# A change to a kernel

A Trainium2 kernel in Tile. Each change is traced through the code before it is run; then its result is given, and at the end why.

## The inputs

The reference program's inputs, by name, type and shape:

~~~text
L0_attn_x: float32 [1, 2048, 512]
L0_attn_w_qkv: float32 [512, 1536]
L0_attn_w_out: float32 [512, 512]
L0_attn_q_gain: float32 [16]
L0_ffn_gate_w: float32 [512, 8]
L0_ffn_w_gate: float32 [8, 512, 352]
L0_ffn_w_up: float32 [8, 512, 352]
L0_ffn_w_down: float32 [8, 352, 512]
L0_ffn_sw_gate: float32 [512, 704]
L0_ffn_sw_up: float32 [512, 704]
L0_ffn_sw_down: float32 [704, 512]
~~~

## The kernel

This version passes the check below. Parts that the changes do not touch are left out, as marked.

~~~python
from contextlib import ExitStack
import numpy as np
import concourse.bass as bass
import concourse.tile as tile
from concourse import mybir
from concourse.masks import make_causal_mask, make_identity
from concourse._compat import with_exitstack
F32 = mybir.dt.float32
AF = mybir.ActivationFunctionType
ALU = mybir.AluOpType
AX = mybir.AxisListType
PSUM = bass.MemoryType.PSUM
P = 128
S = 2048
DM = 512
NH = 16
HD = 32
NC = DM // P
QB = 512
NB = S // QB
NT = S // P
TPB = QB // P
NE = 8
HE = 352
EPS_QK = 1e-6
EPS_LN = 1e-5
MASKED = -1e30
GAIN_MAX = 40.0
def rope_table():
    half = HD // 2
    inv_freq = np.float32(10000.0) ** (-np.arange(half, dtype=np.float32) / np.float32(half))
    theta = np.arange(S, dtype=np.float32)[:, None] * inv_freq[None, :]
# ... lines 33 to 39 stand in the diff
        tc.tile_pool(name="fconst", bufs=1) as fc,
        tc.tile_pool(name="f1", bufs=1) as f1,
        tc.tile_pool(name="f2", bufs=2) as f2,
        tc.tile_pool(name="f3", bufs=3) as f3,
        tc.tile_pool(name="fps_s", bufs=2, space=PSUM) as ps_s,
        tc.tile_pool(name="fps_av", bufs=1, space=PSUM) as ps_av,
        tc.tile_pool(name="fps_m", bufs=3, space=PSUM) as ps_m,
    ):
        ones = fc.tile([P, 32], F32, name="ones")
        nc.gpsimd.memset(ones, 1.0)
        KV, Q, PR = 7, 4, 3
        taken = [0]
        def carve(n, c):
            taken[0] += n
            return mem[:, taken[0] - n : taken[0]].rearrange("p (c m) -> p c m", c=c)
        k_at = [carve(QB, TPB) for _ in range(KV)]
        v_at = [carve(QB, TPB) for _ in range(KV)]
        q_at = [carve(QB, 1)[:, 0, :] for _ in range(Q)]
        qk_at = [carve(2 * QB, TPB) for _ in range(2)]
        pr_at = [carve(4 * QB, 4) for _ in range(PR)]
# ... lines 60 to 74 stand in the diff
        def later(k, what):
            due.setdefault(now[0] + k, []).append(what)
        def x_transposed(t):
            def step():
                pst = psum(f"fps_xT{t}")
                for c in range(NC):
                    nc.tensor.transpose(pst[:, c * P : (c + 1) * P], xs[t][:, c * P : (c + 1) * P], ident)
                nc.scalar.copy(xT[:, t, :], pst)
            return [step]
        def qkv(u, tl):
            g, b = divmod(u, NB)
            t = b * TPB + tl
            ps = []
            def part(cs):
                if not ps:
                    ps.append(psum(f"fps_qkv{u}_{tl}")[:, 0 : 3 * P].rearrange("p (s m) -> p s m", s=3))
                for c in cs:
                    nc.tensor.matmul(
                        ps[0],
# ... lines 94 to 100 left out
            def second():
                part((2, 3))
                nc.scalar.copy(qk_at[u % 2][:, tl, :].rearrange("p (s m) -> p s m", s=2), ps[0][:, 0:2, :])
                nc.scalar.copy(v_at[u % KV][:, tl, :], ps[0][:, 2, :])
                if tl == TPB - 1:
                    norm_rope(u)
            return [first, second]
        def norm_rope(u):
# ... lines 109 to 112 left out
            rn = small.tile([P, 2 * NH], F32, tag="rn", name=f"frn{u}")
            rn4 = rn.rearrange("p (t s h) -> p t s h", t=TPB, s=2)
            half = HD // 2
            rot = qk.rearrange("p t (a d) -> p t a d", d=2 * HD)
            t1, t2 = rot[:, :, :, 0:half], rot[:, :, :, half:HD]
            tiles = rope_sb[:, b * TPB : (b + 1) * TPB, :]
            cos = tiles[:, :, 0:half].unsqueeze(2).to_broadcast([P, TPB, 4, half])
            sin = tiles[:, :, half:HD].unsqueeze(2).to_broadcast([P, TPB, 4, half])
# ... lines 121 to 126 left out
            seed = []
            def roots():
                seed.append(inv_sqrt_seed(nc, small, rn, EPS_QK, f"frn{u}"))
            def scale():
                inv_sqrt_step(nc, small, rn, rn, EPS_QK, seed[0], f"frn{u}")
# ... lines 132 to 153 left out
            for what, k in zip(steps, (0, 0, 1, 1, 2, 2) if u < NB else (1, 2, 3, 4, 5, 6)):
                later(k, what)
            for s in range(2):
                shorts.append((now[0] + (3 if u < NB else 8), qk_transposed(u, s), u))
        ready = set()
        EARLY = 2
        def qk_transposed(u, s):
            def step():
                psr = psum(f"fps_qkT{u}_{s}")
                for tl in range(TPB):
                    nc.tensor.transpose(
                        psr[:, tl * P : (tl + 1) * P], qk_at[u % 2][:, tl, s * P : (s + 1) * P], ident
# ... lines 166 to 177 left out
        def project(t):
            ps = []
            def part(gs):
                if not ps:
                    ps.append(psum(f"fps_o{t}"))
                for g in gs:
                    nc.tensor.matmul(
                        ps[0], xs[t][:, g * P : (g + 1) * P], wo_sb[:, g, :], start=(g == 0), stop=(g == NC - 1)
                    )
            def first():
                part((0, 1))
            def second():
                part((2, 3))
                r = res.pop(t)
                nc.vector.tensor_tensor(r, ps[0], r, ALU.add)
                stats = small.tile([P, 6], F32, tag="ln_stats", name=f"fstats{t}")
                nc.vector.bn_stats(stats, r)
# ... lines 195 to 210 stand in the diff
                psx = psum(f"fps_x1T{t}")
                for c in range(NC):
                    nc.tensor.transpose(psx[:, c * P : (c + 1) * P], xs[t][:, c * P : (c + 1) * P], ident)
                x1T = x1T_at[t]
                nc.scalar.copy(x1T, psx)
                x1T_done(t, x1T)
                if t % TPB == TPB - 1:
                    shorts.insert(0, (now[0] + 1, gates(t // TPB), None))
            return step
        def gates(b):
            def back(by_e):
                def step():
                    pl = psum(f"fps_logits{b}")[:, 0:P]
# ... lines 224 to 228 left out
            def step():
                pg = psum(f"fps_gate{b}")[:, 0:P]
                for c in range(NC):
                    for i in range(TPB):
                        nc.tensor.matmul(
                            pg[32 * i : 32 * i + 32, :],
# ... lines 235 to 239 left out
                by_e = f2.tile([P, QB], F32, tag="y", name=f"fby_e{b}")[:, 0:P]
                nc.scalar.copy(by_e, pg)
                shorts.insert(0, (now[0] + 1, back(by_e), None))
            return step
        units = [(g, b, kt) for g in range(NC) for b in range(NB) for kt in range(TPB * (b + 1))]
        NU = len(units)
# ... lines 246 to 249 left out
        def offset(n):
            g, b, kt = units[n]
            return max(0, kt * P - b * QB)
        pss = {}
        def scores(n):
# ... lines 255 to 257 left out
            pss[n] = [ps_s.tile([P, 2, QB], F32, tag="s", name=f"fps_s{n}_{j}") for j in range(2)]
# ... lines 259 to 280 left out
        def sums(n):
# ... lines 282 to 286 left out
            if kt == 1:
                accs[g, b] = (
                    f2.tile([P, 3, QB], F32, tag="acc3", name=f"facc3_{g}_{b}"),
                    f2.tile([P, 1, QB], F32, tag="acc1", name=f"facc1_{g}_{b}"),
# ... lines 291 to 298 left out
        def values(n):
# ... lines 300 to 302 left out
            if kt == 0:
                avs[g, b] = ps_av.tile([P, QB], F32, tag="av", name=f"fps_av{g}_{b}")
# ... lines 305 to 309 left out
                    start=(kt == 0),
                    stop=(kt == TPB * b + TPB - 1),
                )
            if kt == TPB * b + TPB - 1:
                y = f2.tile([P, QB], F32, tag="y", name=f"fy{g}_{b}")
                nc.scalar.copy(y, avs.pop((g, b)))
                shorts.insert(0, (now[0] + 1, normalize(g, b, y), None))
        def normalize(g, b, y):
            def step():
                pm = psum(f"fps_sum{g}_{b}")
                for i in range(4):
                    acc = accs[g, b][i // 3]
# ... lines 322 to 336 stand in the diff
                        fetch(0)
                        fetch(1)
                    queue.extend((None, project(b * TPB + tl)) for tl in range(TPB))
            return step
        x1T_at = [x1T_kept[:, t * DM : (t + 1) * DM] for t in range(NT // 2)]
        passing = [a.rearrange("p t m -> p (t m)")[:, i : i + DM] for i in (0, DM) for a in qk_at]
        x1T_at += [passing[t % 4] for t in range(NT // 2, NT)]
        queue, shorts, read = [], [], []
        running = []
        def may_start(u, n):
            if u is None:
                return True
            old = u - KV
            return (u < 2 or (u - 2, 1) in ready) and (old < 0 or n - 2 > last_of[old // NB * NB + NB - 1])
        def long_step(n):
            if not running:
                if not queue or not may_start(queue[0][0], n):
                    return False
                running.extend(queue.pop(0)[1])
            running.pop(0)()
            if not running and not read and (not queue or queue[0][0] is None):
                read.append(n)
                x_is_read()
            return True
# ... lines 361 to 367 left out
        with tc.manual_schedule():
            tiles = [(u, tl) for u in range(NB) for tl in range(TPB)]
# ... lines 370 to 372 left out
                for step in qkv(*tiles[i]):
                    step()
            for i in range(2):
                x_transposed(i)[0]()
            for i in range(EARLY * TPB):
                now[0] = i - EARLY * TPB
                tile_step(i)
                for what in due.pop(now[0], []):
                    what()
                for _ in range(2):
                    short_step(now[0])
            scores_idle[0] = False
# ... lines 385 to 390 stand in the diff
                scores_idle[0] = n >= NU
                if n < NU:
                    g, b, kt = units[n]
                    if kt == 0:
                        assert {(g * NB + b, 0)} <= ready, (n, g, b)
                    if kt == b * TPB:
                        assert {(g * NB + b, 1)} <= ready, (n, g, b)
                    scores(n)
                    exps(n, 0)
                    exps(n, 1)
                    causal(n)
                if 0 <= n - 1 < NU:
                    sums(n - 1)
                if n < NT - EARLY * TPB:
# ... lines 405 to 418 stand in the diff
I32 = mybir.dt.int32
BF16 = mybir.dt.bfloat16
def load_expert(nc, dst, g_src, u_src, d_src):
    n = NC * HE
    full = HE // P
    nc.sync.dma_start(dst[:, 0:n].rearrange("p (c h) -> p c h", c=NC), g_src.rearrange("(c p) h -> p c h", p=P))
    nc.sync.dma_start(dst[:, n : 2 * n].rearrange("p (c h) -> p c h", c=NC), u_src.rearrange("(c p) h -> p c h", p=P))
    d = dst[:, 2 * n :].rearrange("p (c m) -> p c m", c=3)
    nc.sync.dma_start(d[:, 0:full, :], d_src[0 : full * P, :].rearrange("(c p) m -> p c m", p=P))
    nc.sync.dma_start(d[0 : HE - full * P, full, :], d_src[full * P : HE, :])
def inv_sqrt(nc, pool, dst, src, eps, name):
    n = src.shape[-1]
    y = pool.tile([P, n], F32, tag=f"is_y{n}", name=f"{name}_y")
    w = pool.tile([P, n], F32, tag=f"is_w{n}", name=f"{name}_w")
    nc.vector.tensor_scalar(src, src, eps, None, ALU.add)
    nc.vector.tensor_scalar(y.bitcast(I32), src.bitcast(I32), -0.5, float(0x5F3759DF), ALU.mult, ALU.add)
    for i in range(3):
        nc.vector.tensor_tensor(w, src, y, ALU.mult)
        nc.vector.scalar_tensor_tensor(w, w, -0.5, y, ALU.mult, ALU.mult)
        nc.vector.scalar_tensor_tensor(dst if i == 2 else y, w, 1.5, y, ALU.add, ALU.mult)
def inv_sqrt_seed(nc, pool, src, eps, name):
    n = src.shape[-1]
    y = pool.tile([P, n], F32, tag=f"is_y{n}", name=f"{name}_y")
    nc.scalar.activation(y, src, AF.Ln, bias=eps)
    nc.scalar.activation(y, y, AF.Exp, scale=-0.5)
    return y
def inv_sqrt_step(nc, pool, dst, src, eps, y, name):
    n = src.shape[-1]
    w = pool.tile([P, n], F32, tag=f"is_w{n}", name=f"{name}_w")
    nc.vector.scalar_tensor_tensor(w, src, eps, y, ALU.add, ALU.mult)
    nc.vector.scalar_tensor_tensor(w, w, -0.5, y, ALU.mult, ALU.mult)
    nc.vector.scalar_tensor_tensor(dst, w, 1.5, y, ALU.add, ALU.mult)
def shared_parts(shared):
    full = 2 * HE // P * P
    cut = lambda lo, n, c: shared[:, lo : lo + n].rearrange("p (c h) -> p c h", c=c)
    n = NC * full
    return cut(0, n, NC), cut(n, n, NC), cut(2 * n, NC * P, NC), cut(2 * n + NC * P, (full // P + 1) * DM, full // P + 1)
def load_shared_expert(nc, shared, sw_gate, sw_up, sw_down):
    wg, wu, wm, wd = shared_parts(shared)
    full = 2 * HE // P * P
    half = P // 2
    by_chunk = lambda a: a.rearrange("(c p) h -> p c h", p=P)
    nc.sync.dma_start(wg, by_chunk(sw_gate[:, 0:full]))
    nc.sync.dma_start(wu, by_chunk(sw_up[:, 0:full]))
    nc.sync.dma_start(wm[:, :, 0:half], by_chunk(sw_gate[:, full:]))
    nc.sync.dma_start(wm[:, :, half:], by_chunk(sw_up[:, full:]))
# ... lines 465 to 470 stand in the diff
        for t in range(NT):
            pst = ps_gl.tile([P, DM], F32, tag="x", name=f"ps_glT{t}")
            for c in range(NC):
                nc.tensor.transpose(pst[:, c * P : (c + 1) * P], xs[t][:, c * P : (c + 1) * P], ident)
            x1T = x1T_place(t)
            nc.scalar.copy(x1T, pst)
            x1T_done(t, x1T)
            pg = ps_gl.tile([P, NE], F32, tag="g", name=f"ps_gl{t}")
            for c in range(NC):
                nc.tensor.matmul(pg, x1T[:, c * P : (c + 1) * P], gw[:, c, 0:NE], start=(c == 0), stop=(c == NC - 1))
            nc.vector.tensor_copy(logits[:, t, :], pg)
def sparse_moe(tc, big, shared, xs, ident, logits, w_gate, w_up, w_down, x1d, x1Td, x1T_kept, yd, accd, out):
    nc = tc.nc
    NHC = (HE + P - 1) // P
    widths = [min(P, HE - c * P) for c in range(NHC)]
    with (
        tc.tile_pool(name="mconst", bufs=1) as mc,
        tc.tile_pool(name="m1", bufs=1) as m1,
        tc.tile_pool(name="m2", bufs=2) as m2,
        tc.tile_pool(name="m4", bufs=4) as m4,
        tc.tile_pool(name="m5", bufs=5) as m5,
        tc.tile_pool(name="ps_x", bufs=1, space=PSUM) as ps_x,
        tc.tile_pool(name="ps_gu", bufs=2, space=PSUM) as ps_gu,
        tc.tile_pool(name="ps_h", bufs=1, space=PSUM) as ps_h,
        tc.tile_pool(name="ps_d", bufs=2, space=PSUM) as ps_d,
    ):
        ones = mc.tile([P, P], F32, name="mones")
        nc.gpsimd.memset(ones, 1.0)
        lent_early = big[:, 5 * EW + NT // 2 * DM : 6 * EW]
        before = big[:, 3 * EW + 2 * NT * NTILES :][:, 0:P]
        nc.gpsimd.affine_select(before, ones, [[1, P]], ALU.is_gt, 0.0, base=0, channel_multiplier=-1)
# ... lines 502 to 508 left out
        after = 3 * EW + 2 * NT * NTILES
        places_i = big[:, after + P : after + 2 * P].bitcast(I32)
        nc.gpsimd.iota(places_i, [[1, P]], base=0, channel_multiplier=0)
        places = lent_early[:, 0:P]
        nc.vector.tensor_copy(places, places_i)
        row_i = m1.tile([P, 1], I32, name="row_i")
        nc.gpsimd.iota(row_i, [[0, 1]], base=0, channel_multiplier=1)
        row = mc.tile([P, 1], F32, name="row_number")
        nc.vector.tensor_copy(row, row_i)
        tile_no = places[:, 0:NT]
        at_place = big[:, 4 * EW : 4 * EW + NT * P].bitcast(BF16).rearrange("p (k t m) -> p k t m", k=2, t=NT)
        at_tile = big[:, 3 * EW : 3 * EW + 2 * NT * NTILES].bitcast(BF16)
        at_tile = at_tile.rearrange("p (k t d i) -> p k t d i", k=2, t=NT, d=2)
        rows_of = mc.tile([P, NTILES], I32, name="rows_of")
        taken = [(NE - 1) * EW]
# ... lines 524 to 534 stand in the diff
            stats = m2.tile([P, 6], F32, tag="ln_stats", name=f"stats{name}")
            nc.vector.bn_stats(stats, src)
            mv = m2.tile([P, 2], F32, tag="ln_mv", name=f"mv{name}")
            nc.vector.bn_aggr(mv, stats)
            rstd = m2.tile([P, 1], F32, tag="ln_rstd", name=f"rstd{name}")
            inv_sqrt(nc, m2, rstd, mv[:, 1:2], EPS_LN, f"ln{name}")
            nc.vector.tensor_scalar(dst, src, mv[:, 0:1], rstd, ALU.subtract, ALU.mult)
        def by_expert(name):
            return lent(NT * NE).rearrange("p (t e) -> p t e", t=NT)
        sc = by_expert("sc")
        def wide(a):
            return a.unsqueeze(2).to_broadcast([P, NT, NE])
        def reduced(src, op, name):
# ... lines 548 to 553 left out
        nc.vector.reciprocal(rsum, reduced(sc, ALU.add, "lsum"))
# ... lines 555 to 560 left out
        for k in range(2):
# ... lines 562 to 568 left out
            hots.append(hot)
            tops.append(top)
# ... lines 571 to 585 left out
        slot, start = (lent(2 * NT).rearrange("p (k t) -> p k t", k=2) for _ in range(2))
        def place():
# ... lines 588 to 629 left out
            nc.vector.tensor_scalar(table, expert, float(EW), None, ALU.mult)
        def place_choice(k):
            for t in range(0, NT, TPB):
                few = slice(t, t + TPB)
                nc.vector.tensor_tensor(
                    at_place[:, k, few, :],
                    slot[:, k, few].unsqueeze(2).to_broadcast([P, TPB, P]),
                    places.unsqueeze(1).to_broadcast([P, TPB, P]),
                    ALU.is_equal,
                )
            low, high = at_tile[:, k, :, 0, :], at_tile[:, k, :, 1, :]
            full = [P, NT, NTILES]
            nc.vector.tensor_tensor(
                low, start[:, k, :].unsqueeze(2).to_broadcast(full), tile_starts.unsqueeze(1).to_broadcast(full), ALU.is_equal
            )
            nc.gpsimd.tensor_tensor(high, low, tile_no.unsqueeze(2).to_broadcast(full), ALU.mult)
            nc.vector.tensor_scalar(low, low, row, None, ALU.mult)
        def locate():
            pl = ps_x.tile([P, 2 * NTILES], F32, tag="x", name="ps_rows_of")
            for k in range(2):
                for t in range(NT):
                    nc.tensor.matmul(
                        pl,
                        at_place[:, k, t, :],
                        at_tile[:, k, t, :, :].rearrange("p d i -> p (d i)"),
                        start=(k == 0 and t == 0),
                        stop=(k == 1 and t == NT - 1),
                    )
            tiles_of = lent(NTILES)
            nc.vector.tensor_scalar(tiles_of, pl[:, NTILES:], float(P), None, ALU.mult)
            nc.vector.tensor_tensor(rows_of, pl[:, 0:NTILES], tiles_of, ALU.add)
        def load_routed(e):
# ... lines 662 to 668 stand in the diff
                a = x1T_kept[:, b * BT * DM : (b + 1) * BT * DM]
            else:
                n = b - NBL // 2
                a = spare[:, 0 : BT * DM] if n == 0 else big[:, (n - 1) * BT * DM : n * BT * DM]
            return a
        def read_block(b):
# ... lines 675 to 713 stand in the diff
            for tl, pd in enumerate(pds):
                for j in range(CH - 1):
                    nc.tensor.matmul(
                        pd, hid[:, j, tl * P : (tl + 1) * P], wd[:, j, :], start=(j == 0), stop=False
                    )
            for tl, pd in enumerate(pds):
                rows = slice(tl * P // 2, (tl + 1) * P // 2)
                nc.tensor.matmul(
                    pd, hid[rows, CH - 1, tl * P : (tl + 1) * P], wd[rows, CH - 1, :], start=False, stop=True
                )
            for tl, pd in enumerate(pds):
                done(b * BT + tl, pd)
        DIRECT = 2 * BT
        def row_of(t):
            if t < DIRECT:
                held[t] = xs[t]
            else:
                held[t] = m5.tile([P, DM], F32, tag="row", name=f"x1_{t}")
                nc.sync.dma_start(held[t], x1d[t * P : (t + 1) * P, :])
        def first_done(t, pd):
            x1 = held.pop(t)
# ... lines 735 to 744 left out
        def transposed(i):
            src = fetched.pop(i)
# ... lines 747 to 749 left out
            xT = m2.tile([P, NC, P], F32, tag="xT", name=f"xT{i}")
            nc.any.tensor_copy(xT, pst)
            return xT
        def hidden_transposed(i, h):
# ... lines 754 to 756 left out
            hT = m2.tile([P, NHC, P], F32, tag="hT", name=f"hT{i}")
# ... lines 758 to 760 left out
        def down(i, hT, at_e):
            pd = ps_d.tile([P, DM], F32, tag="d", name=f"ps_dr{i}")
            for c, w in enumerate(widths):
                nc.tensor.matmul(
                    pd,
                    hT[:w, c, :],
                    big[:w, bass.ds(at_e + (2 * NC * HE + c * DM), DM)],
# ... lines 768 to 773 left out
        def with_experts(t, acc):
            for k in range(2):
                y = m4.tile([P, DM], F32, tag="y", name=f"y{k}_{t}")
# ... lines 777 to 783 left out
        def read_rows(b):
            for t in range(b * BT, (b + 1) * BT):
                row_of(t)
            for t in range(b * BT - HALF, (b + 1) * BT - HALF):
                held[t] = m5.tile([P, DM], F32, tag="row", name=f"old{t}")
                nc.sync.dma_start(held[t], accd[t * P : (t + 1) * P, :])
        def early_rows(t):
            with_experts(t, held[t])
        def old_rows(t):
            acc = held.pop(t)
            with_experts(t, acc)
            finish(t, acc)
        def second_done(t, pd):
            acc = held.pop(t)
            nc.vector.tensor_tensor(acc, pd, acc, ALU.add)
# ... lines 799 to 821 stand in the diff
            xT = transposed(0)
            shared_down(NBL // 2 - 1, first_done)
            read_block(NBL // 2)
            def routed(todo, first_xT):
                prev, xT = None, first_xT
                for i in todo:
                    if i + 3 in todo:
                        fetch(i + 3)
                    at_e = nc.tensor.value_load(table[0:1, i : i + 1], min_val=0, max_val=(NE - 1) * EW)
                    for kind, at in (("g", 0), ("u", NC * HE)):
                        ps = ps_gu.tile([P, HE], F32, tag=kind, name=f"ps_{kind}r{i}")
                        for c in range(NC):
                            nc.tensor.matmul(
                                ps,
                                xT[:, c, :],
                                big[:, bass.ds(at_e + (at + c * HE), HE)],
# ... lines 838 to 840 left out
                        if kind == "g":
                            h = m2.tile([P, HE], F32, tag="h", name=f"h{i}")
                            nc.scalar.activation(h, ps, AF.Silu)
# ... lines 844 to 847 left out
                        else:
                            nc.vector.tensor_tensor(h, ps, h, ALU.mult)
# ... lines 850 to 855 left out
            shared_up(NBL // 2, 0)
# ... lines 857 to 859 left out
        with tc.If(needed > 0), in_order():
            for i in range(USUAL, NTILES):
                fetch(i)
            last = routed(range(USUAL, NTILES), transposed(USUAL))
            hT = hidden_transposed(last[0], last[1])
            down(last[0], hT, last[2])
        with in_order():
            work = {}
            for b in range(NBL // 2, NBL):
                first = b * BT
                work[b] = [lambda t=first + k: early_rows(t) for k in range(BT)]
                work[b] += [lambda t=first - HALF + k: old_rows(t) for k in range(BT)]
            for b in range(NBL // 2, NBL):
                for j in range(CH):
                    if (b, j) != (NBL // 2, 0):
                        shared_up(b, j)
                    if j == 0:
                        if b > NBL // 2:
                            shared_down(b - 1, second_done)
                        read_rows(b)
                        if b + 1 < NBL:
                            read_block(b + 1)
                    elif work[b]:
                        work[b].pop(0)()
            shared_down(NBL - 1, second_done)
def general_attention(tc, mem, more, x1d, xs, wq_sb, wo_sb, gain, rope_sb, ident, pow_mh, layer_norm, small):
    nc = tc.nc
    with (
        tc.tile_pool(name="aconst2", bufs=1) as ac,
        tc.tile_pool(name="pp", bufs=6) as pp,
        tc.tile_pool(name="ps_s", bufs=5, space=PSUM) as ps_s,
        tc.tile_pool(name="ps_av", bufs=1, space=PSUM) as ps_av,
        tc.tile_pool(name="ps_m", bufs=2, space=PSUM) as ps_m,
    ):
        mask = ac.tile([P, P], F32, name="mask")
        make_causal_mask(nc, mask, MASKED)
        kT, vn = ([
            mem[:, (i * NB + b) * NC * QB : (i * NB + b + 1) * NC * QB].rearrange("p (c m) -> p c m", c=NC)
            for b in range(NB)
        ] for i in range(2))
        def turn(at, n, t, w):
            return more[:, at + t % n * w : at + (t % n + 1) * w]
        sq_at = mem[:, 2 * NB * NC * QB : 2 * NB * NC * QB + 2 * DM]
        qks, qTs = {}, {}
        def qkv(t):
            b, tl = divmod(t, TPB)
            pst = ps_m.tile([P, QB], F32, tag="m", name=f"ps_xT{t}")
            for c in range(NC):
                nc.tensor.transpose(pst[:, c * P : (c + 1) * P], xs[t][:, c * P : (c + 1) * P], ident)
            xT = turn(0, 2, t, DM).rearrange("p (c m) -> p c m", c=NC)
            nc.vector.tensor_copy(xT.rearrange("p c m -> p (c m)"), pst)
            qk = turn(2 * DM, 2, t, 2 * DM)
            for s in range(3):
                psq = ps_m.tile([P, QB], F32, tag="m", name=f"ps_qkv{t}_{s}")
# ... lines 914 to 921 left out
                dst = qk[:, s * DM : (s + 1) * DM] if s < 2 else vn[b][:, tl, :]
# ... lines 923 to 925 left out
            rn = small.tile([P, 2 * NH], F32, tag="rn", name=f"rn{t}")
# ... lines 927 to 934 left out
            half = HD // 2
            even = qk.rearrange("p (h r d) -> p h r d", r=2, d=HD)[:, :, 0, :]
            t1, t2 = even[:, :, 0:half], even[:, :, half:HD]
            cos = rope_sb[:, t, 0:half].unsqueeze(1).to_broadcast([P, NH, half])
            sin = rope_sb[:, t, half:HD].unsqueeze(1).to_broadcast([P, NH, half])
# ... lines 940 to 947 left out
        def qk_transposed(t):
            b, tl = divmod(t, TPB)
            qk = qks.pop(t)
            qTs[t] = turn(6 * DM, 3, t, DM).rearrange("p (c m) -> p c m", c=NC)
            for s, dst in ((0, qTs[t]), (1, kT[b][:, :, tl * P : (tl + 1) * P])):
                psr = ps_m.tile([P, NC, P], F32, tag="m", name=f"ps_qkT{t}_{s}")
# ... lines 954 to 958 left out
        def probabilities(t, g, i):
            b, tl = divmod(t, TPB)
            r = slice(32 * i, 32 * i + 32)
            if i == 0:
                sums[t, g] = small.tile([P, 4, NB], F32, tag="sums", name=f"sums{t}_{g}")
            mx = small.tile([P, NB], F32, tag="mx", name=f"mx{t}_{g}_{i}")
            st = []
            for j in range(b + 1):
                w = QB if j < b else (tl + 1) * P
                ps = ps_s.tile([P, QB], F32, tag="s", name=f"ps_s{t}_{g}_{i}_{j}")
                nc.tensor.matmul(
                    ps[:, :w], qTs[t][r, g, :], kT[j][r, g, :w], start=True, stop=(j < b)
                )
                if j == b:
                    nc.tensor.matmul(ps[:, w - P : w], ident, mask, start=False, stop=True)
                nc.vector.tensor_reduce(
                    mx[:, j : j + 1], ps[:, :w], AX.X, ALU.max, negate=(b == 0)
                )
                st.append((ps, w))
            negmax = mx[:, 0:1]
            if b > 0:
                nm = small.tile([P, 1], F32, tag="nm", name=f"nm{t}_{g}_{i}")
# ... lines 981 to 983 left out
            for j, (ps, w) in enumerate(st):
                e = pp.tile([P, QB], F32, tag="p", name=f"p{t}_{g}_{i}_{j}")
                nc.scalar.activation(
                    e[:, :w], ps[:, :w], AF.Exp, bias=negmax, accum_out=sums[t, g][:, i, j : j + 1]
                )
                pr.append((e, w))
            return t, g, i, pr
        def values(t, g, i, pr):
            b, tl = divmod(t, TPB)
            h = 4 * g + i
            if i == 0:
                avs[t, g] = ps_av.tile([P, P], F32, tag="av", name=f"ps_av{t}_{g}")
            av = avs[t, g]
            for j, (e, w) in enumerate(pr):
                pm = ps_m.tile([P, QB], F32, tag="m", name=f"ps_pT{t}_{g}_{i}_{j}")
                for at in range(0, w, P):
                    nc.tensor.transpose(pm[:, at : at + P], e[:, at : at + P], ident)
                pT = pp.tile([P, QB], F32, tag="pT", name=f"pT{t}_{g}_{i}_{j}")
                nc.any.tensor_copy(pT[:, :w], pm[:, :w])
# ... lines 1003 to 1012 left out
            if g == 0:
                yT[t] = turn(9 * DM, 2, t, DM).rearrange("p (c m) -> p c m", c=NC)
            sm = sums.pop((t, g))
            rec = small.tile([P, 4], F32, tag="rec", name=f"rec{t}_{g}")
            if b > 0:
                nc.vector.tensor_reduce(rec, sm[:, :, : b + 1], AX.X, ALU.add)
                nc.vector.reciprocal(rec, rec)
            else:
                nc.vector.reciprocal(rec, sm[:, :, 0])
            wide = small.tile([P, 4, HD], F32, tag="wide", name=f"wide{t}_{g}")
            nc.gpsimd.tensor_copy(wide, rec.unsqueeze(2).to_broadcast([P, 4, HD]))
            pm = ps_m.tile([P, QB], F32, tag="m", name=f"ps_rec{t}_{g}")
            nc.tensor.transpose(pm[:, 0:P], wide.rearrange("p h d -> p (h d)"), ident)
            recT = small.tile([P, P], F32, tag="recT", name=f"recT{t}_{g}")
            nc.any.tensor_copy(recT, pm[:, 0:P])
            nc.vector.tensor_tensor(yT[t][:, g, :], avs.pop((t, g)), recT, ALU.mult)
        def project(t):
            y = yT.pop(t)
            po = ps_m.tile([P, QB], F32, tag="m", name=f"ps_o{t}")
# ... lines 1032 to 1040 left out
        last = None
        for t in range(NT):
            if t + ahead < NT:
                qkv(t + ahead)
            for g in range(NC):
                for i in range(4):
                    now = probabilities(t, g, i)
                    if last is not None:
                        values(*last)
                    last = now
# ... lines 1051 to 1054 left out
        values(*last)
# ... lines 1056 to 1073 left out
):
    nc = tc.nc
    const = ctx.enter_context(tc.tile_pool(name="const", bufs=1))
    small = ctx.enter_context(tc.tile_pool(name="small", bufs=4))
# ... lines 1078 to 1082 left out
    big = const.tile([P, NE * EW], F32, name="big")
    shared = const.tile([P, 2 * EW], F32, name="shared")
    logits = const.tile([P, NT, NE], F32, name="logits")
    taken = [NE * EW]
    def carve(n):
        taken[0] -= n
        return big[:, taken[0] : taken[0] + n]
    xa = carve(NT * DM).rearrange("p (t m) -> p t m", t=NT)
    xs = [xa[:, t, :] for t in range(NT)]
    dram = ctx.enter_context(tc.tile_pool(name="dram", bufs=1, space=bass.MemoryType.DRAM))
    x1d = dram.tile([S, DM], F32, name="x1d")
    x1Td = dram.tile([P, NT // 2 * DM], F32, name="x1Td")
    yd = dram.tile([NTILES * P, DM], F32, name="yd")
    accd = dram.tile([S // 2, DM], F32, name="accd")
    x1T_kept = big[:, 5 * EW : 5 * EW + NT // 2 * DM]
    def x1T_done(t, a):
        n = t - NT // 2
        if n >= 0:
            nc.sync.dma_start(x1Td[:, n * DM : (n + 1) * DM], a)
    def layer_norm(dst, src):
        stats = small.tile([P, 6], F32, tag="ln_stats", name="ln_stats")
        nc.vector.bn_stats(stats, src)
        mv = small.tile([P, 2], F32, tag="ln_mv", name="ln_mv")
        nc.vector.bn_aggr(mv, stats)
        rstd = small.tile([P, 1], F32, tag="ln_rstd", name="ln_rstd")
# ... lines 1108 to 1113 stand in the diff
        gain = ac.tile([P, NH], F32, name="gain")
        nc.sync.dma_start(gain, q_gain.partition_broadcast(P))
        wq_sb = [carve(3 * DM) for _ in range(NC)]
        def load_x(b):
            for t in range(b * TPB, (b + 1) * TPB):
                nc.sync.dma_start(xs[t], x[0, t * P : (t + 1) * P, :])
        def load_w(g):
            cols = slice(g * P, (g + 1) * P)
            for c in range(NC):
                nc.sync.dma_start(
                    wq_sb[c].rearrange("p (s m) -> p s m", s=3)[:, :, cols],
                    w_qkv[c * P : (c + 1) * P, :].rearrange("p (s m) -> p s m", s=3)[:, :, cols],
                )
# ... lines 1127 to 1142 left out
        mem = big[:, 0 : taken[0]]
        gabs = ac.tile([P, NH], F32, name="gabs")
        nc.vector.scalar_tensor_tensor(gabs, gain, -1.0, gain, ALU.mult, ALU.max)
        neg_gmax = ac.tile([P, 1], F32, name="neg_gmax")
        nc.vector.tensor_reduce(neg_gmax, gabs, AX.X, ALU.max, negate=True)
        small_gain = ac.tile([P, 1], F32, name="small_gain")
        nc.vector.tensor_scalar(small_gain, neg_gmax, -GAIN_MAX, None, ALU.is_ge)
        choice = ac.tile([P, 1], mybir.dt.int32, name="choice")
        nc.vector.tensor_copy(choice, small_gain)
        bounded = nc.values_load(
            choice[0:1, 0:1], min_val=0, max_val=1, skip_runtime_bounds_check_because="it is a comparison"
        )
        with tc.If(bounded > 0) as branch:
# ... lines 1156 to 1162 stand in the diff
            load_shared()
            def x1T_place(t):
# ... lines 1165 to 1170 stand in the diff
    "L0_attn_w_qkv",
    "L0_attn_w_out",
    "L0_attn_q_gain",
    "L0_ffn_gate_w",
    "L0_ffn_w_gate",
    "L0_ffn_w_up",
    "L0_ffn_w_down",
    "L0_ffn_sw_gate",
    "L0_ffn_sw_up",
    "L0_ffn_sw_down",
]
_OUTS = [((1, S, DM), "float32")]
def kernel(**inputs):
# ... lines 1184 to 1192 left out
    for name, a in given.items():
        arrays[f"in_{name}_dram"] = a
        args.append(
            nc.dram_tensor(f"in_{name}_dram", a.shape, _mybir.dt.from_np(a.dtype), kind="ExternalInput").ap()
        )
    for i, (shape, dtype) in enumerate(_OUTS):
        dt = _mybir.dt.from_np(_np.dtype(dtype))
        args.append(nc.dram_tensor(f"out_{i}_dram", shape, dt, kind="ExternalOutput").ap())
# ... lines 1201 to 1205 left out
~~~

## The check

Each version is built for the chip and then run in the instruction-level simulator with its race detector on. The run must end, and the outputs must be finite and agree with the reference within bounds. A version can fail by a data race, a semaphore race, a deadlock, NaN or inf, wrong values, a read of memory that it has not written, or a refusal by the build. The simulator fills memory that was never written with NaN and refuses most reads of bytes that still belong to an earlier tile. Tile gives a tile its slot at its first write; tiles of one tag take their slots in the order in which the code first writes them, while other ready work may be reordered; a deadlock over slots is found when the kernel is built. The race detector takes semaphore waits and drains, with what follows from them, as order. Queue order serves between TensorE's matmuls and transposes, except in the row-tile case below; on another engine it does not order a compute instruction's write after an earlier compute instruction's read, whatever the distance. It also counts as data races, when nothing orders them, two engines on one PSUM bank and 32-partition quadrant, reads included; two matmuls from different row tiles of one tiling mode into one bank and quadrant; and two Pool instructions in which different Q7 cores both read or both write the same 16 partitions, the cores being counted from each operand's start partition. A wait on an engine's compute instruction covers its earlier compute instructions. Most reads of SBUF or PSUM bytes last written under another tensor's name are refused, padding included.

## Change 1, to the kernel above

~~~diff
--- before.py
+++ after.py
@@ -33,7 +33,7 @@
     return np.concatenate([np.cos(theta), np.sin(theta)], axis=1).astype(np.float32)
 def fast_attention(
     tc, mem, xT, xa, x, x1d, wq_sb, wo_sb, gain, rope_sb, gw, logits, ident, neg_gmax, small, x_is_read,
-    x1T_kept, x1T_done,
+    x1T_kept, x1T_done, more_pieces,
 ):
     nc = tc.nc
     with (
@@ -60,15 +60,12 @@
         sq_at = carve(2 * QB, 4)
         xs = [xa[:, t, :] for t in range(NT)]
         scores_idle = [True]
-        lone = [0, None]
+        turn = [0]
         def psum(name):
             if scores_idle[0]:
-                lone[0] += 1
-                if lone[0] % 7 in (3, 5):
-                    lone[1] = ps_s.tile([P, 2, QB], F32, tag="s", name=name)
-                    return lone[1][:, 0, :]
-                if lone[0] % 7 in (4, 6):
-                    return lone[1][:, 1, :]
+                turn[0] += 1
+                if turn[0] % 5 in (2, 4):
+                    return ps_s.tile([P, 2, QB], F32, tag="s", name=name)[:, 0, :]
             return ps_m.tile([P, QB], F32, tag="m", name=name)
         due = {}
         now = [0]
@@ -195,16 +192,23 @@
                 mv = small.tile([P, 2], F32, tag="ln_mv", name=f"fmv{t}")
                 nc.vector.bn_aggr(mv, stats)
                 seed = []
+                last = now[0] + 1 >= NU
                 def normed():
                     rstd = small.tile([P, 1], F32, tag="ln_rstd", name=f"frstd{t}")
-                    inv_sqrt_step(nc, small, rstd, mv[:, 1:2], EPS_LN, seed[0], f"fln{t}")
+                    if last:
+                        inv_sqrt(nc, small, rstd, mv[:, 1:2], EPS_LN, f"fln{t}")
+                    else:
+                        inv_sqrt_step(nc, small, rstd, mv[:, 1:2], EPS_LN, seed[0], f"fln{t}")
                     nc.vector.tensor_scalar(xs[t], r, mv[:, 0:1], rstd, ALU.subtract, ALU.mult)
                     nc.sync.dma_start(x1d[t * P : (t + 1) * P, :], xs[t])
                     shorts.append((now[0] + 1, gate_transposed(t), None))
                     if t + 2 < NT:
                         fetch(t + 2)
-                later(1, lambda: seed.append(inv_sqrt_seed(nc, small, mv[:, 1:2], EPS_LN, f"fln{t}")))
-                later(2, normed)
+                if last:
+                    normed()
+                else:
+                    later(1, lambda: seed.append(inv_sqrt_seed(nc, small, mv[:, 1:2], EPS_LN, f"fln{t}")))
+                    later(2, normed)
             return [first, second]
         def gate_transposed(t):
             def step():
@@ -322,15 +326,21 @@
                     nc.tensor.matmul(pm[32 * i : 32 * i + 32, :], ones, acc[:, i % 3, :], start=True, stop=True)
                 del accs[g, b]
                 rec = f1.tile([P, QB], F32, tag="rec", name=f"frec{g}_{b}")
+                if now[0] >= NU:
+                    nc.vector.reciprocal(rec, pm)
+                    later(1, lambda: divide(rec, 1.0))
+                    return
                 nc.scalar.activation(rec, pm, AF.Ln)
                 nc.scalar.activation(rec, rec, AF.Exp, scale=-1.0)
-                later(1, lambda: divide(rec, pm))
-            def divide(rec, pm):
+                later(1, lambda: refine(rec, pm))
+            def refine(rec, pm):
                 nc.vector.tensor_tensor(pm, pm, rec, ALU.mult)
                 nc.vector.scalar_tensor_tensor(rec, pm, -2.0, rec, ALU.add, ALU.mult)
+                divide(rec, -1.0)
+            def divide(rec, sign):
                 by_tile = lambda a: a.rearrange("p (t m) -> p t m", t=TPB)
                 nc.vector.scalar_tensor_tensor(
-                    xa[:, b * TPB : (b + 1) * TPB, g * P : (g + 1) * P], by_tile(y), -1.0, by_tile(rec), ALU.mult, ALU.mult
+                    xa[:, b * TPB : (b + 1) * TPB, g * P : (g + 1) * P], by_tile(y), sign, by_tile(rec), ALU.mult, ALU.mult
                 )
                 if g == NC - 1:
                     if b == 0:
@@ -385,6 +395,7 @@
             for u in range(NB, NC * NB):
                 for tl in range(TPB):
                     queue.append((u, qkv(u, tl)))
+            fillers = more_pieces(psum, [mem[:, i * QB : i * QB + W] for i in (2, 3)])
             n = 0
             while n < NU + 2 or queue or running or shorts or due:
                 now[0] = n
@@ -405,14 +416,21 @@
                     tile_step(n + EARLY * TPB)
                 else:
                     long_step(n)
+                    if n >= NU:
+                        long_step(n)
                 if 0 <= n - 2 < NU:
                     values(n - 2)
                 for what in due.pop(n, []):
                     what()
+                if n - NU in (0, 7, 8, 9):
+                    fillers.pop(0)()
                 short_step(n)
                 if n >= NU:
                     short_step(n)
+                if n - NU in (2, 3):
+                    fillers.pop(0)()
                 n += 1
+            assert not fillers
 EW = 2 * NC * HE + 3 * DM
 NTILES = (2 * S + NE * (P - 1)) // P
 USUAL = 2 * S // P + NE // 2
@@ -465,6 +483,37 @@
     nc.sync.dma_start(wd[:, 0 : full // P, :], by_chunk(sw_down[0:full, :]))
     for rows in (slice(0, half), slice(half, P)):
         nc.sync.dma_start(wd[rows, full // P, :], sw_down[full:, :])
+CH = (2 * HE + P - 1) // P
+BT = 2
+W = BT * P
+def hidden(a):
+    return a.rearrange("p (c m) -> p c m", c=CH)
+def shared_up_piece(nc, shared, x, hid, j, psum, act):
+    wg, wu, wm, _ = shared_parts(shared)
+    x = x.rearrange("p (t c m) -> p t c m", t=BT, c=NC)
+    def product(tag, w, lo):
+        ps = psum(tag)
+        for c in range(NC):
+            nc.tensor.matmul(
+                ps.rearrange("p (t m) -> p t m", t=BT),
+                w[:, c, lo : lo + P],
+                x[:, :, c, :],
+                start=(c == 0),
+                stop=(c == NC - 1),
+            )
+        return ps
+    if j < CH - 1:
+        pg = product("g", wg, j * P)
+        nc.scalar.activation(act, pg, AF.Silu)
+        pu = product("u", wu, j * P)
+        nc.vector.tensor_tensor(hid[:, j, :], pu, act, ALU.mult)
+    else:
+        half = P // 2
+        pm = product("u", wm, 0)
+        nc.scalar.activation(act[half:, :], pm[:half, :], AF.Silu)
+        nc.vector.tensor_tensor(hid[0:half, j, 0:P], pm[half:, 0:P], act[half:, 0:P], ALU.mult)
+        nc.vector.tensor_tensor(hid[half:, j, P:], pm[half:, P:], act[half:, P:], ALU.mult)
+HID0 = 2 * EW - CH * W
 def gate_logits(tc, xs, gw, logits, ident, x1T_place, x1T_done):
     nc = tc.nc
     with tc.tile_pool(name="ps_gl", bufs=2, space=PSUM) as ps_gl:
@@ -524,11 +573,6 @@
         def lent(n):
             taken[0] += n
             return big[:, taken[0] - n : taken[0]]
-        CH = 6
-        BT = 2
-        W = BT * P
-        def hidden(a):
-            return a.rearrange("p (c m) -> p c m", c=CH)
         hid_lent = [hidden(lent(CH * W)) for _ in range(2)]
         spare = m1.tile([P, CH * W], F32, name="spare")
         def layer_norm(dst, src, name):
@@ -662,7 +706,7 @@
             load_expert(nc, big[:, e * EW : (e + 1) * EW], w_gate[e], w_up[e], w_down[e])
         HALF = NT // 2
         NBL = NT // BT
-        wg, wu, wm, wd = shared_parts(shared)
+        wd = shared_parts(shared)[3]
         hids, held = {}, {}
         def block_of_x(b):
             if b < NBL // 2:
@@ -675,39 +719,19 @@
             n = b - NBL // 2
             nc.sync.dma_start(block_of_x(b), x1Td[:, n * BT * DM : (n + 1) * BT * DM])
         def hid_of(b):
+            if b == 0:
+                return hidden(big[:, HID0 : HID0 + CH * W])
             if b == NBL // 2 - 1:
                 return hidden(spare[:, :])
             if b < NBL // 2:
                 return hid_lent[b % 2]
             return hidden(big[:, (3 * BT * DM + b % 2 * CH * W) :][:, 0 : CH * W])
         def shared_up(b, j):
-            x = block_of_x(b).rearrange("p (t c m) -> p t c m", t=BT, c=NC)
-            hid = hid_of(b)
             name = f"s{b}_{j}"
-            def product(tag, w, lo):
-                ps = ps_gu.tile([P, W], F32, tag=tag, name=f"ps_{tag}{name}")
-                for c in range(NC):
-                    nc.tensor.matmul(
-                        ps.rearrange("p (t m) -> p t m", t=BT),
-                        w[:, c, lo : lo + P],
-                        x[:, :, c, :],
-                        start=(c == 0),
-                        stop=(c == NC - 1),
-                    )
-                return ps
-            if j < CH - 1:
-                pg = product("g", wg, j * P)
-                act = m2.tile([P, HE], F32, tag="h", name=f"act{name}")[:, 0:W]
-                nc.scalar.activation(act, pg, AF.Silu)
-                pu = product("u", wu, j * P)
-                nc.vector.tensor_tensor(hid[:, j, :], pu, act, ALU.mult)
-            else:
-                half = P // 2
-                pm = product("u", wm, 0)
-                act = m2.tile([P, HE], F32, tag="h", name=f"act{name}")[:, 0:W]
-                nc.scalar.activation(act[half:, :], pm[:half, :], AF.Silu)
-                nc.vector.tensor_tensor(hid[0:half, j, 0:P], pm[half:, 0:P], act[half:, 0:P], ALU.mult)
-                nc.vector.tensor_tensor(hid[half:, j, P:], pm[half:, P:], act[half:, P:], ALU.mult)
+            def psum(tag):
+                return ps_gu.tile([P, W], F32, tag=tag, name=f"ps_{tag}{name}")
+            act = m2.tile([P, HE], F32, tag="h", name=f"act{name}")[:, 0:W]
+            shared_up_piece(nc, shared, block_of_x(b), hid_of(b), j, psum, act)
         def shared_down(b, done):
             hid = hid_of(b)
             pds = [ps_d.tile([P, DM], F32, tag="d", name=f"ps_ds{b * BT + tl}") for tl in range(BT)]
@@ -799,23 +823,24 @@
             finish(t, acc)
         in_order = lambda: tc.manual_schedule(engines={mybir.EngineType.PE, mybir.EngineType.SP})
         with in_order():
-            loads = {(0, 0): 0, (0, 3): 1, (1, 0): 2, (1, 4): 3, (2, 0): 4, (2, 3): 6, (3, 1): 7, (3, 5): 5}
-            for b in range(NBL // 2):
+            loads = {(1, 0): 0, (1, 1): 1, (1, 3): 2, (2, 3): 3, (2, 4): 4, (3, 0): 6, (3, 2): 7, (3, 5): 5}
+            for tl in range(BT):
+                row_of(tl)
+            for b in range(1, NBL // 2):
                 for j in range(CH):
                     shared_up(b, j)
                     if j == 0:
-                        if b > 0:
-                            shared_down(b - 1, first_done)
+                        shared_down(b - 1, first_done)
                         for tl in range(BT):
                             row_of(b * BT + tl)
                     if (b, j) in loads:
                         load_routed(loads[b, j])
-                    if (b, j) == (0, 3):
+                    if (b, j) == (1, 3):
                         count()
                         place()
-                    if (b, j) in ((0, 4), (1, 0)):
-                        place_choice(b)
-                    if (b, j) == (1, 3):
+                    if (b, j) in ((1, 4), (2, 0)):
+                        place_choice(b - 1)
+                    if (b, j) == (2, 3):
                         locate()
             for i in range(3):
                 fetch(i)
@@ -1108,6 +1133,13 @@
         nc.gpsimd.tensor_scalar(rstd, mv[:, 1:2], EPS_LN, None, ALU.add)
         nc.gpsimd.tensor_tensor(rstd, rstd, pow_mh[:, 0:1], ALU.pow)
         nc.vector.tensor_scalar(dst, src, mv[:, 0:1], rstd, ALU.subtract, ALU.mult)
+    def first_block(psum, acts):
+        def piece(j):
+            return lambda: shared_up_piece(
+                nc, shared, x1T_kept[:, 0 : BT * DM], hidden(big[:, HID0 : HID0 + CH * W]), j,
+                lambda tag: psum(f"ps_{tag}s0_{j}")[:, 0:W], acts[j % 2],
+            )
+        return [piece(j) for j in range(CH)]
     def load_shared():
         load_shared_expert(nc, shared, sw_gate, sw_up, sw_down)
     with tc.tile_pool(name="aconst", bufs=1) as ac, tc.tile_pool(name="asmall", bufs=3) as asmall:
@@ -1156,7 +1188,7 @@
             xT = shared[:, 0 : NT * DM].rearrange("p (t m) -> p t m", t=NT)
             fast_attention(
                 tc, mem, xT, xa, x, x1d, wq_sb, wo_sb, gain, rope_sb, gw, logits, ident, neg_gmax, asmall, load_shared,
-                x1T_kept, x1T_done,
+                x1T_kept, x1T_done, first_block,
             )
         with branch.Else():
             general_attention(tc, mem, shared, x1d, xs, wq_sb, wo_sb, gain, rope_sb, ident, pow_mh, layer_norm, asmall)
@@ -1165,6 +1197,12 @@
                 n = t if t < NT // 2 else t % 4
                 return (x1T_kept if t < NT // 2 else mem)[:, n * DM : (n + 1) * DM]
             gate_logits(tc, xs, gw, logits, ident, x1T_place, x1T_done)
+            with tc.tile_pool(name="ps_first", bufs=4, space=PSUM) as ps_first:
+                for piece in first_block(
+                    lambda name: ps_first.tile([P, QB], F32, tag="f", name=name),
+                    [mem[:, i * QB : i * QB + W] for i in (4, 5)],
+                ):
+                    piece()
     sparse_moe(tc, big, shared, xs, ident, logits, w_gate, w_up, w_down, x1d, x1Td, x1T_kept, yd, accd, out)
 _INS = [
     "L0_attn_x",
~~~

### Trace

1. The diff, in order:
   - `fast_attention` takes `more_pieces`.
   - `psum` takes tag "s" for 2 of each 5 calls and uses only half 0.
   - `project` has an immediate `normed` for the last tiles, using `inv_sqrt`.
   - `normalize` uses `reciprocal` when `now[0] >= NU`, and `divide` takes a sign.
   - The main loop gets `fillers`, popped at n-NU in (0,7,8,9) and (2,3), with activations in `mem` at slots 2 and 3.
   - `CH`, `BT`, `W` and `hidden` move to module level, where `shared_up_piece` (the body of `shared_up`) and a new `HID0` join them.
   - In `sparse_moe`, `hid_of(0)` is `big` at `HID0`, the loop begins at b=1, and `loads`, `count`, `place`, `place_choice` and `locate` sit at new places.
   - `first_block` is built, and the Else branch runs its pieces from `ps_first`.

2. Are six pieces popped, and before the loop ends? `CH` = (704+127)//128 = 6, and the pops are 0, 2, 3, 7, 8, 9, six in all. `values(NU-1)` runs at n=NU+1, so `normalize` runs near NU+2 and `divide` at NU+3. Four projects of two steps, two steps a trip, take NU+4 to NU+7. `gate_transposed` of the last tile is then at NU+8, `gates` at NU+9 and `back` at NU+10. The loop therefore reaches NU+9, and `assert not fillers` holds.

3. Do the filler buffers hold live data? `EW` = 2·4·352+1536 = 4352, so `HID0` = 8704-1536 = 7168. The carves run k 0..3584, v 3584..7168, q 7168..9216. The hidden block 7168..8704 is thus `q_at[0..2]`, last used by units of u = 12, 13, 14. Scores run only for n < NU, and the pieces are written in the code at n ≥ NU, so dependency tracking puts the writes after the reads. The activations are `k_at[2]` and `k_at[3]`, last u = 9 and 10. The g=3 units take slots 12%7=5, 6, 0 and 1. No live key is hit.

4. What do the pieces read? `x1T_kept[:, 0:1024]` is written by `gate_transposed` for tiles 0 and 1, which belong to b=0 of g=3, many trips before NU. `shared` is loaded by `x_is_read` once the qkv steps are gone from the queue. Both precede the pieces in code. The PSUM slices are `[:, 0:256]` fp32, within a bank, and each tile of tag "s" that `psum` hands out is used through half 0 only. VectorE gets one PSUM input per instruction (`pu` with SBUF `act`), which the Trainium skill's PSUM page allows.

5. The last-tile paths. `inv_sqrt` adds eps to `mv` and starts from the integer seed, as for the other layer norms. For `normalize`, the old chain gives rec·(pm·rec-2), which is -1/pm, and multiplies by -1.0. The new tail gives 1/pm with sign 1.0. These agree.

6. Else branch. `ps_first` opens after `gate_logits` has returned and its pool closed; four one-bank buffers fit. Activations lie at 2048..2304 and 2560..2816, outside the four 512-column passing places 0..2048. Nothing is disturbed.

7. The first blocks of `sparse_moe`. At (1,0) `shared_down(0)` reads hid 7168..8704 and then load 0 writes 0..4352. At (1,1) load 1 writes 4352..8704, after that read in the code. The `row_of` of tiles 0..3 uses `xs` at 26624..28672, under expert 6 (26112..30464). Load 6 is at (3,0), after `shared_down(1)` at (2,0) has consumed tiles 2 and 3. Load 7 at (3,2) follows the `shared_down(2)` of (3,0). Load 5 at (3,5) follows that trip's `shared_up(3,5)`. These close.

8. Loads 3 and 4 against the routing tables. `at_tile = big[:, 3 * EW : 3 * EW + 2 * NT * NTILES]` begins at 13056. `NTILES` = (4096+1016)//128 = 39, so its length is 2·16·39 = 1248 columns. Expert 3 is 13056..17408, so it covers the whole table. `at_place` is 17408..19456, under expert 4. Is each load after `locate()`? Load 4 at (2,4) is. Load 3 is at (2,3), the same trip as `locate`.

9. Order inside trip (2,3). The body has `if (b, j) in loads: load_routed(loads[b, j])` first, and only afterwards `if (b, j) == (2, 3): locate()`. Before the change load 3 was at (1,4) and `locate` at (1,3), so the load came later. Now load 3 is written in the code ahead of the matmuls. `place_choice(0)` at (1,4) and `place_choice(1)` at (2,0) fill `at_tile`, load 3 replaces it, and the matmuls read it. Tile takes its dependencies from code order, so the matmul waits for the DMA. There is no race, only wrong contents on every schedule.

10. What is read. The first DMA of `load_expert` fills columns 0..1408 of the expert with `w_gate[3]` in fp32, on all 128 partitions, covering the 1248 columns. `locate` reads them as bf16. Even half-words are low mantissa halves; for general fp32 weights about one in 256 has an all-ones exponent, NaN or inf. Each (k,t) has 78 half-words, so each output column keeps its parity. An even column gathers 2·16·128 = 4096 such half-words, about 16 of them non-finite. `at_place` is one-hot, and 0 times inf or NaN is NaN, so even columns of `pl` become NaN. `rows_of` column i adds columns i and 39+i, which have opposite parity, so each column of the sum has a NaN term before it goes to int32.

11. Is the name rule met instead? Both are views of `big`, so the read is not refused as foreign bytes. The lines of `fetch` that use `rows_of` are not printed. A bad row index there would come after the NaN in `pl`. If the weights' low halves happened to be harmless, the rows would simply be wrong.

12. Forecast: the swap of load 3 and `locate` in trip (2,3) is certain on every schedule, and nothing earlier was found failing. The first visible sign should be NaN in `ps_rows_of`. An out-of-bounds gather or wrong values are the lesser alternatives.

Verdict before the run: it produces NaN or inf (chance of passing: 4 in 100).

### Result

The version produced NaN or inf.

~~~text
NonfiniteError: big_69 has 11 nan elements, 0.11017628205128205%
~~~

## Trying a fix

Step 9 found it: load 3 precedes `locate()` in trip (2,3). The message fits: 11 NaN are 0.1102% of 9984, that is 128 x 78, one `at_tile[:, k, t, :, :]` operand in `big`. The table must be read before the load; swapping the two statements keeps the new places.

~~~diff
--- before.py
+++ after.py
@@ -834,4 +834,6 @@
                         for tl in range(BT):
                             row_of(b * BT + tl)
+                    if (b, j) == (2, 3):
+                        locate()
                     if (b, j) in loads:
                         load_routed(loads[b, j])
@@ -841,6 +843,4 @@
                     if (b, j) in ((1, 4), (2, 0)):
                         place_choice(b - 1)
-                    if (b, j) == (2, 3):
-                        locate()
             for i in range(3):
                 fetch(i)
~~~

All 32 matmuls of `locate` now read `at_tile` before load 3 overwrites 13056..17408, and load 4 at (2,4) still follows the last read of `at_place`. `place_choice(1)` at (2,0) stays ahead. No tile is added, so space is unchanged. Load 2 now precedes `count` and `place`; their left-out lines likely keep nothing in 8704..13056. That and an attention fault hidden until later checks are the remaining risks. Chance of passing: 88 in 100.

The patched version passed the check.

The run bears out the order of load and `locate` as the fault; it was not run on a chip. The patch cures it and keeps every new load place; it gives up only load 3's start ahead of `locate`, which was the fault. The forecast's "keep nothing in 8704..13056" guessed at left-out lines of `count` and `place`; the pass shows no harm there without showing those lines. Both hunks are one move, tested together.

## Why change 1 failed

The rule: Tile orders accesses to overlapping columns as they are written, so a load written ahead of a table's last reader replaces the table for that reader. Before the change, load 3 at (1, 4) came one trip after `locate` at (1, 3), so the order of the two tests inside a trip did not matter. A chip would read the same wrong bytes (not run).

The trace in hindsight. The forecast was right, by the true cause. Steps 8 and 9 decided it.

A statement in step 12 is false: "The first visible sign should be NaN in `ps_rows_of`". The message names `big_69`, so the NaN was reported in a view of `big`, most likely the matmul's operand, and not in `ps_rows_of`. Step 5's "as for the other layer norms" is too wide: of the printed ones only `layer_norm` in `sparse_moe` calls `inv_sqrt`, while the earlier tiles of `project` start from `inv_sqrt_seed` (Ln and Exp) and the outer `layer_norm` uses `ALU.pow`.

Step 10's rate of one in 256 would give about 19 or 20 non-finite among the 4992 low halves of one such operand; 11 NaN were counted.

The failing run settles step 11's doubt about harmless low halves, and the pass of the patched version shows no second fault behind this one. Step 3's placing of `q_at` by unit rests on left-out lines.

To carry over. When loads into a shared buffer are rescheduled by loop position, compare each load's column range with every table still living there. Then check which branch comes first inside a trip that both loads and consumes.
